# A change to a kernel

A Trainium2 kernel in Tile. Each change is traced through the code before it is run; then its result is given, and at the end why.

## The inputs

From the reference program:

~~~python
kernel_name = 'mk_conv_preact_d4_conv_nhwc96_e064d3'
~~~

The reference program's inputs, by name, type and shape:

~~~text
x: float32 [8, 64, 64, 96]
L0_conv_in_proj_w: float32 [384, 96]
L0_conv_conv_w: float32 [192, 1, 3, 3]
L0_conv_conv_b: float32 [192]
L0_conv_x_proj_w: float32 [4, 48, 192]
L0_conv_dt_proj_w: float32 [4, 192, 16]
L0_conv_dt_proj_b: float32 [4, 192]
L0_conv_A_logs: float32 [768, 16]
L0_conv_Ds: float32 [768]
L0_conv_ln_gamma: float32 [192]
L0_conv_ln_beta: float32 [192]
L0_conv_out_proj_w: float32 [96, 192]
L1_conv_in_proj_w: float32 [384, 96]
L1_conv_conv_w: float32 [192, 1, 3, 3]
L1_conv_conv_b: float32 [192]
L1_conv_x_proj_weight: float32 [4, 38, 192]
L1_conv_dt_projs_weight: float32 [4, 192, 6]
L1_conv_dt_projs_bias: float32 [4, 192]
L1_conv_A_logs: float32 [768, 16]
L1_conv_Ds: float32 [768]
L1_conv_out_norm_w: float32 [192]
L1_conv_out_norm_b: float32 [192]
L1_conv_out_proj_w: float32 [96, 192]
L2_conv_in_proj_w: float32 [384, 96]
L2_conv_conv_w: float32 [192, 1, 3, 3]
L2_conv_conv_b: float32 [192]
L2_conv_x_proj_w: float32 [4, 38, 192]
L2_conv_dt_projs_w: float32 [4, 192, 6]
L2_conv_dt_projs_b: float32 [4, 192]
L2_conv_A_logs: float32 [4, 192, 16]
L2_conv_Ds: float32 [4, 192]
L2_conv_ln_g: float32 [192]
L2_conv_ln_b: float32 [192]
L2_conv_out_proj_w: float32 [96, 192]
L3_conv_W_in: float32 [384, 96]
L3_conv_conv_w: float32 [192, 3]
L3_conv_conv_b: float32 [192]
L3_conv_W_x: float32 [38, 192]
L3_conv_W_dt: float32 [192, 6]
L3_conv_b_dt: float32 [192]
L3_conv_A_log: float32 [192, 16]
L3_conv_D: float32 [192]
L3_conv_W_out: float32 [96, 192]
~~~

## The kernel

This version passes the check below.

~~~python
from contextlib import ExitStack, contextmanager
from types import SimpleNamespace
import numpy as np
import concourse.bass as bass
import concourse.tile as tile
from concourse import mybir
from concourse._compat import with_exitstack
F32 = mybir.dt.float32
AF = mybir.ActivationFunctionType
ALU = mybir.AluOpType
PSUM = bass.MemoryType.PSUM
DRAM = bass.MemoryType.DRAM
NB, H, W, C = 8, 64, 64, 96
L = H * W
DI = 192
NS = 16
NT = 3
NJ = 8
NH = 4
CH = 512
NCH = L // CH
NB4 = 4
GROUP = 3
SEL, IDENT, GROUPS, MEAN = 0, 64, 192, 288
NEGMEAN, CEN_A, CEN_B, ONE, EPS, N_CONST = 416, 544, 672, 736, 737, 738
class Layer:
    def __init__(self, dirs, rank, order, taps, norm):
        self.dirs, self.rank, self.order, self.taps, self.norm = dirs, rank, order, taps, norm
        self.x_rows = 33 + rank if dirs == 1 else 64 + 33 + rank
        at = 0
        for name, n in (
            ("win_x", DI),
            ("win_z", DI),
            ("x_proj", min(dirs, 2) * 2 * self.x_rows),
            ("dt_w", dirs * (DI + NS)),
            ("a_log", dirs * NT * NJ),
            ("d", dirs * 2),
            ("conv_b", 2),
            ("conv_w", 2 * taps),
            ("gamma", 2),
            ("beta", 2),
            ("w_out", 2 * C),
        ):
            setattr(self, name, at)
            at += n
        self.width = at
LAYERS = [
    Layer(4, 16, "cross", 9, True),
    Layer(4, 6, "serpentine", 9, True),
    Layer(4, 6, "cross", 9, True),
    Layer(1, 6, "plain", 3, False),
]
W_MAX = max(y.width for y in LAYERS)
def pieces(order, across, c):
    o = 8 * c
    if order != "serpentine":
        if across:
            return [(lambda s: s, lambda y: y[:, :, o : o + 8].rearrange("p h w -> p w h"))]
        return [(lambda s: s, lambda y: y[:, o : o + 8, :])]
    up = slice(63 - o, 55 - o if o < 56 else None, -1)
    if not across:
        return [
            (lambda s: s[:, :, 0::2], lambda y: y[:, o : o + 8, 0::2]),
            (lambda s: s[:, :, 1::2], lambda y: y[:, up, 1::2]),
        ]
    right, left = slice(o, o + 8, 2), slice(o + 1, o + 8, 2)
    mirrored = slice(63 - o, 55 - o if o < 56 else None, -2)
    mirrored_odd = slice(62 - o, 55 - o if o < 56 else None, -2)
    even, odd = slice(0, 64, 2), slice(1, 64, 2)
    turned = "p h w -> p w h"
    return [
        (lambda s: s[:, 0::2, even], lambda y: y[:, even, right].rearrange(turned)),
        (lambda s: s[:, 1::2, even], lambda y: y[:, slice(63, None, -2), left].rearrange(turned)),
        (lambda s: s[:, 0::2, odd], lambda y: y[:, slice(62, None, -2), mirrored].rearrange(turned)),
        (lambda s: s[:, 1::2, odd], lambda y: y[:, odd, mirrored_odd].rearrange(turned)),
    ]
@contextmanager
def tables(tc, name):
    load = tc.keep_in_program_order(tc.nc.scalar.preload_act_table_set(name))
    with tc.issue_after(load.ins):
        yield
@with_exitstack
def kernel_body(ctx: ExitStack, tc: tile.TileContext, x_in, const_in, *rest):
    nc = tc.nc
    packs, convs, x_out = rest[:4], rest[4:8], rest[8]
    def pool(name, bufs, space=None):
        kind = {} if space is None else {"space": space}
        return ctx.enter_context(tc.tile_pool(name=name, bufs=bufs, **kind))
    env = SimpleNamespace(
        packs=packs,
        convs=convs,
        wts=pool("wts", 1),
        big=pool("big", 1),
        hpool=pool("h", 6),
        cpool=pool("c", 3),
        diags=pool("diag", 3),
        upool=pool("u", 4),
        deltas=pool("delta", 6),
        decays=pool("decay", 6),
        turned=pool("turned", 2),
        small=pool("small", 2),
        dram=pool("dram", 2, DRAM),
        ps_b=pool("ps_b", 2, PSUM),
        ps_y=pool("ps_y", 1, PSUM),
        ps_m=pool("ps_m", 2, PSUM),
    )
    env.const = pool("one", 1).tile([128, N_CONST], F32, name="const")
    nc.sync.dma_start(env.const, const_in)
    with tc.For_i(0, x_in.shape[0], 1) as b:
        of = x_in[bass.ds(b, 1)].rearrange("o c l -> (o c) l")
        x = load_x(tc, env, of)
        for n, ly in enumerate(LAYERS):
            if n == len(LAYERS) - 1:
                to = x_out[bass.ds(b, 1)].rearrange("o c l -> (o c) l")
            else:
                to = env.dram.tile([C, L], F32, tag="x", name=f"x_mem{n}")
            x = layer(tc, env, x, of, to, n, ly)
            of = to
def load_x(tc, env, of):
    x = [env.hpool.tile([128, L // 2], F32, tag="h", name="x")[0:C] for _ in range(2)]
    for r in range(2):
        tc.nc.sync.dma_start(x[r], of[:, r * L // 2 : (r + 1) * L // 2])
    return x
def layer(tc, env, x, x_of, x_to, n, ly):
    nc = tc.nc
    const, small, big = env.const, env.small, env.big
    sel = const[:, SEL : SEL + 64]
    ident = const[:, IDENT : IDENT + 128]
    mean_w = const[:, MEAN : MEAN + 128]
    R, K = ly.rank, ly.dirs
    XP = 33 + R
    def mm(name):
        return env.ps_m.tile([128, CH], F32, tag="mm", name=name)
    def wide(name):
        return env.ps_b.tile([128, 2 * CH], F32, tag="dbu", name=name)
    def chunk(c):
        return x[c // 4][:, c % 4 * CH : c % 4 * CH + CH]
    def piece(name):
        return env.deltas.tile([128, CH], F32, tag="delta", name=name)
    w = env.wts.tile([128, W_MAX], F32, tag="w", name=f"w{n}")[:, : ly.width]
    nc.sync.dma_start(w, env.packs[n])
    image = ly.taps == 9
    by_pe = 128 if image else DI
    taps = env.cpool.tile([C, 9 * DI], F32, tag="c", name=f"taps{n}")
    taps = taps[:, : ly.taps * by_pe].rearrange("p (t d) -> p t d", d=by_pe)
    of = env.convs[n].rearrange("(t d) -> t d", d=DI)[:, 0:by_pe]
    nc.sync.dma_start(taps, of.partition_broadcast(C))
    win_x = w[0:C, ly.win_x : ly.win_x + DI]
    d = env.wts.tile([128, 2], F32, tag="d", name=f"d{n}")
    def fold():
        of = win_x[:, 0:by_pe].unsqueeze(1).to_broadcast([C, ly.taps, by_pe])
        nc.vector.tensor_tensor(taps, taps, of, ALU.mult)
        for o, np_ in enumerate((128, 64)):
            at = ly.d + o * K
            nc.vector.tensor_reduce(
                d[0:np_, o : o + 1], w[0:np_, at : at + K], mybir.AxisListType.X, ALU.add
            )
    stats = small.tile([C, NCH, 6], F32, name="stats")
    for c in range(NCH):
        nc.vector.bn_stats(stats[:, c, :], chunk(c))
    E = mybir.EngineType
    by_hand = ExitStack()
    by_hand.enter_context(tc.manual_schedule(engines={E.PE, E.DVE, E.Activation, E.Pool}))
    mv = small.tile([C, 2], F32, name="mv")
    nc.vector.bn_aggr(mv, stats)
    groups = const[0:C, GROUPS : GROUPS + C]
    m_ps = mm("m_ps")
    nc.tensor.matmul(m_ps[0:C, 0:1], groups, mv[:, 0:1], start=True, stop=True)
    mean = small.tile([C, 1], F32, name="mean")
    nc.vector.tensor_copy(mean, m_ps[0:C, 0:1])
    off = small.tile([C, 1], F32, name="off")
    nc.vector.tensor_tensor(off, mv[:, 0:1], mean, ALU.subtract)
    var = small.tile([C, 1], F32, name="var")
    nc.vector.scalar_tensor_tensor(var, off, off, mv[:, 1:2], ALU.mult, ALU.add)
    v_ps = mm("v_ps")
    nc.tensor.matmul(v_ps[0:C, 0:1], groups, var, start=True, stop=True)
    scale = small.tile([C, 1], F32, name="scale")
    with tables(tc, "natural_log_exp_and_others"):
        nc.scalar.activation(scale, v_ps[0:C, 0:1], AF.Ln, bias=const[0:C, EPS : EPS + 1])
        nc.scalar.activation(scale, scale, AF.Exp, scale=-0.5)
        n_a = K * NT * NJ
        neg_a = env.wts.tile([128, 4 * NT * NJ], F32, tag="neg_a", name=f"neg_a{n}")[:, :n_a]
        nc.scalar.activation(neg_a, w[:, ly.a_log : ly.a_log + n_a], AF.Exp)
        nc.vector.tensor_scalar(neg_a, neg_a, -1.0, None, ALU.mult)
    shift = small.tile([C, 1], F32, name="shift")
    nc.vector.scalar_tensor_tensor(shift, mean, -1.0, scale, ALU.mult, ALU.mult)
    xn = big.tile([C, (H + 2) * (W + 2)], F32, tag="big0", name="xn")
    if image:
        xn = xn.rearrange("p (h w) -> p h w", w=W + 2)
        nc.gpsimd.memset(xn[:, 0 :: H + 1, :], 0.0)
        nc.gpsimd.memset(xn[:, 1 : H + 1, 0 :: W + 1], 0.0)
    else:
        nc.gpsimd.memset(xn[:, 0:2], 0.0)
    def norm(c):
        if image:
            to = xn[:, 1 + 8 * c : 9 + 8 * c, 1 : W + 1]
            of = chunk(c).rearrange("p (h w) -> p h w", w=W)
        else:
            to, of = xn[:, 2 + c * CH : 2 + (c + 1) * CH], chunk(c)
        nc.vector.tensor_scalar(to, of, scale, shift, ALU.mult, ALU.add)
    u_mem = [env.dram.tile([DI, L], F32, tag=f"u{o}", name=f"u{o}_{n}") for o in range(min(K, 2))]
    serpentine = ly.order == "serpentine"
    halves = [slice(0, 64), slice(64, 128)]
    widths = ((0, 128), (128, 64))
    def single(o, name):
        return env.ps_y.tile([128, CH], F32, tag=f"y{o}", name=name)
    def as_rows(ap):
        return ap.rearrange("p (h w) -> p h w", w=W)
    u0 = {
        half: [env.hpool.tile([128, L // 2], F32, tag="h", name="u0") for _ in range(2)]
        for half in (1, 0)
    }
    def u_chunk(half, c):
        return u0[half][c // 4][0 : widths[half][1], c % 4 * CH : c % 4 * CH + CH]
    def to_memory(half, c):
        d0, nd = widths[half]
        nc.sync.dma_start(u_mem[0][d0 : d0 + nd, c * CH : (c + 1) * CH], u_chunk(half, c))
    there = set()
    def activate(half, c, of, o=0):
        nd = widths[half][1]
        bias = w[64 * o : 64 * o + nd, ly.conv_b + half : ly.conv_b + half + 1]
        got, to = as_rows(of[64 * o : 64 * o + nd]), as_rows(u_chunk(half, c))
        if not serpentine:
            nc.scalar.activation(to, got, AF.Silu, bias=bias)
            to_memory(half, c)
            return
        even, odd = slice(0, W, 2), slice(1, W, 2)
        turned = as_rows(u_chunk(half, NCH - 1 - c))[:, ::-1, odd]
        nc.scalar.activation(to[:, :, even], got[:, :, even], AF.Silu, bias=bias)
        nc.scalar.activation(turned, got[:, :, odd], AF.Silu, bias=bias)
        there.add((half, c))
        if (half, NCH - 1 - c) in there:
            to_memory(half, c)
            to_memory(half, NCH - 1 - c)
    sums = {}
    def by_taps(half, both, first=0, end=ly.taps):
        d0, nd = widths[half]
        if first == 0:
            sums[half, both[0]] = mm("conv")
        p = sums[half, both[0]]
        for t in range(first, end):
            for o, c in enumerate(both):
                part = p[64 * o : 64 * o + nd]
                if image:
                    rhs = xn[:, 8 * c + t // 3 : 8 * c + t // 3 + 8, t % 3 : t % 3 + W]
                    part = as_rows(part)
                else:
                    rhs = xn[:, c * CH + t : (c + 1) * CH + t]
                nc.tensor.matmul(
                    part, taps[:, t, d0 : d0 + nd], rhs, start=t == 0, stop=t == ly.taps - 1
                )
    def close(half, c):
        p = sums.pop((half, c))
        activate(half, c, p)
        if half == 1:
            activate(half, c + 4, p, 1)
    def by_columns(half):
        d0, nd = widths[half]
        if half == 1:
            u1 = env.hpool.tile([128, L // 2], F32, tag="h", name="u1")
            parts = [u1[0:64], u1[64:128]]
        else:
            parts = [
                env.hpool.tile([128, L // 2], F32, tag="h", name="u1"),
                env.diags.tile([128, L // 2], F32, tag="diag", name="u1"),
            ]
        for v, part in enumerate(parts):
            to = part.rearrange("p (w h) -> p w h", h=H)
            for r in range(2):
                of = u0[half][r][0:nd].rearrange("p (h w) -> p w h", w=W)
                engine = nc.vector if r == 0 else nc.gpsimd
                here = slice(32 * v, 32 * v + 32)
                if serpentine:
                    left = slice(63 - 32 * v, 31 - 32 * v if v == 0 else None, -1)
                    up, down = slice(32 * r, 32 * r + 32, 2), slice(32 * r + 1, 32 * r + 32, 2)
                    engine.tensor_copy(to[:, :, up], of[:, here, 0::2])
                    engine.tensor_copy(to[:, :, down], of[:, left, 1::2])
                else:
                    engine.tensor_copy(to[:, :, 32 * r : 32 * r + 32], of[:, here, :])
            nc.sync.dma_start(u_mem[1][d0 : d0 + nd, v * L // 2 : (v + 1) * L // 2], part)
    def make_ys():
        return [big.tile([128, L], F32, tag=f"big{o}", name=f"y{o}") for o in range(2)]
    work = scans(
        tc, env, n, ly, w, u_mem, lambda half: u_chunk(half, 0), d, neg_a, make_ys, mm, wide
    )
    early = next(work)
    if not image:
        early_at = {2: early.project, 3: early.turn, 5: early.turn_back, 6: early.keep_delta}
        with tables(tc, "silu_and_others"):
            for c in (0, 4, 1, 5, 2, 6, 3, 7):
                norm(c)
                if c == 4:
                    fold()
            for at, (half, c) in enumerate(((0, 0), (1, 0), (0, 1), (0, 2))):
                by_taps(half, (c,) if half == 0 else (c, c + 4))
                close(half, c)
                if at in early_at:
                    early_at[at]()
        with tables(tc, "natural_log_exp_and_others"):
            early.softplus()
        with tables(tc, "silu_and_others"):
            for at, (half, c) in enumerate(
                ((0, 3), (0, 4), (1, 1), (0, 5), (1, 2), (0, 6), (1, 3), (0, 7)), 4
            ):
                by_taps(half, (c,) if half == 0 else (c, c + 4))
                if at in early_at:
                    early_at[at]()
                close(half, c)
                if at == 6:
                    early.load()
    else:
        for c in (0, 4, 3, 1, 5, 2, 6, 7):
            norm(c)
            if c == 5:
                fold()
        xin = big.tile([128, 2, 34, W + 2], F32, tag="big1", name="xin")
        nc.gpsimd.memset(xin[:, :, :, 0 :: W + 1], 0.0)
        nc.gpsimd.memset(xin[:, 0, 0, :], 0.0)
        nc.gpsimd.memset(xin[0:64, 1, 0, :], 0.0)
        nc.gpsimd.memset(xin[64:128, 1, 33, :], 0.0)
        def in_proj(half, rows_):
            n_, p = len(rows_[0]), wide("xin")[:, 0:CH]
            d0, nd = widths[half]
            for o, r in enumerate(rows_):
                nc.tensor.matmul(
                    as_rows(p[64 * o : 64 * o + nd, 0 : n_ * W]),
                    win_x[:, d0 : d0 + nd],
                    xn[:, r[0] + 1 : r[0] + 1 + n_, 1 : W + 1],
                    start=True,
                    stop=True,
                )
            return as_rows(p[:, 0 : n_ * W])
        def enter(half, c):
            blocks = [range(8 * c + o, 8 * c + 8 + o) for o in (0, 32)[: half + 1]]
            p = in_proj(half, blocks)
            nc.scalar.copy(xin[:, half, 1 + 8 * c : 9 + 8 * c, 1 : W + 1], p)
        def edges():
            edge = in_proj(1, (range(32, 33), range(31, 32)))
            nc.scalar.copy(xin[0:64, 1, 33:34, 1 : W + 1], edge[0:64])
            nc.scalar.copy(xin[64:128, 1, 0:1, 1 : W + 1], edge[64:128])
            nc.scalar.copy(xin[:, 0, 33:34, 1 : W + 1], in_proj(0, (range(32, 33),)))
        def tap(half, c, t):
            at = ly.conv_w + 9 * half + t
            of = xin[:, half, 8 * c + t // 3 : 8 * c + t // 3 + 8, t % 3 : t % 3 + W]
            return of, w[:, at : at + 1]
        def by_vector(half, c, bank):
            acc = env.ps_y.tile([128, CH], F32, tag=f"y{bank}", name="acc")
            sums[half, c] = acc
            for t in range(9):
                of, by = tap(half, c, t)
                if t == 0:
                    nc.vector.tensor_scalar(as_rows(acc), of, by, None, ALU.mult)
                else:
                    nc.vector.scalar_tensor_tensor(
                        as_rows(acc), of, by, as_rows(acc), ALU.mult, ALU.add
                    )
        def by_two(c, first, end):
            for t in range(first, end):
                of, by = tap(0, c, t)
                if t == 0:
                    sums[0, c] = env.decays.tile([128, CH], F32, tag="d_a", name="acc")
                    nc.scalar.activation(as_rows(sums[0, c]), of, AF.Copy, scale=by)
                else:
                    more = piece("more")
                    nc.scalar.activation(as_rows(more), of, AF.Copy, scale=by)
                    nc.gpsimd.tensor_tensor(sums[0, c], sums[0, c], more, ALU.add)
        with tables(tc, "silu_and_others"):
            enter(0, 0)
            enter(1, 0)
            edges()
            enter(0, 1)
            enter(1, 1)
            for at, (half, c) in enumerate(((1, 2), (1, 3), (0, 2), (0, 3))):
                by_two(0, 2 * at, 2 * at + 2)
                enter(half, c)
            by_two(0, 8, 9)
            by_vector(1, 0, 0)
            by_vector(1, 3, 1)
            by_taps(0, (7,))
            close(1, 0)
            by_two(1, 0, 6)
            close(0, 0)
            by_two(1, 6, 9)
            close(1, 3)
            close(0, 7)
            by_taps(0, (6,), 0, 2)
            early.project()
            by_taps(0, (6,), 2, 5)
            by_vector(1, 1, 0)
            by_two(2, 0, 3)
            early.turn()
            by_taps(0, (6,), 5, 9)
            close(1, 1)
            by_vector(1, 2, 1)
        with tables(tc, "natural_log_exp_and_others"):
            early.softplus(lambda: by_vector(0, 3, 0))
        with tables(tc, "silu_and_others"):
            close(0, 6)
            close(0, 1)
            close(1, 2)
            early.load()
            by_taps(0, (5,), 0, 5)
            by_two(2, 3, 9)
            early.turn_back()
            by_taps(0, (5,), 5, 9)
            early.keep_delta()
            close(0, 5)
            by_taps(0, (4,))
            by_columns(1)
            close(0, 3)
            close(0, 2)
            close(0, 4)
            by_columns(0)
    with tables(tc, "natural_log_exp_and_others"):
        ys = next(work)
    by_hand.close()
    y_a, y_b = ys
    x = load_x(tc, env, x_of)
    def single(o, name):
        return env.ps_y.tile([128, CH], F32, tag=f"y{o}", name=name)
    chunks = [slice(c * CH, (c + 1) * CH) for c in range(NCH)]
    if ly.norm:
        with tables(tc, "natural_log_exp_and_others"):
            neg, cen_a = const[:, NEGMEAN : NEGMEAN + 128], const[:, CEN_A : CEN_A + 128]
            cen_b = const[:, CEN_B : CEN_B + 64]
            for c in range(0, NCH, 2):
                pair = chunks[c : c + 2]
                ca, cb = wide("ca").rearrange("p (o l) -> p o l", o=2), mm("cb")
                for o, s in enumerate(pair):
                    nc.tensor.matmul(ca[:, o], cen_a, y_a[:, s], start=True, stop=False)
                    nc.tensor.matmul(ca[:, o], neg, y_b[:, s], start=False, stop=True)
                for first, weights, y in ((True, neg[:, 0:64], y_a), (False, cen_b, y_b)):
                    for s, at in zip(pair, halves):
                        nc.tensor.matmul(cb[at], weights, y[:, s], start=first, stop=not first)
                sq_b = piece("sq_b")
                nc.scalar.activation(sq_b, cb, AF.Square)
                var = [single(o, "var") for o in range(2)]
                for o in range(2):
                    sq_a = piece("sq_a")
                    nc.scalar.activation(sq_a, ca[:, o], AF.Square)
                    nc.tensor.matmul(var[o], mean_w, sq_a, start=True, stop=False)
                for o, at in enumerate(halves):
                    nc.tensor.matmul(var[o], mean_w[at], sq_b[at], start=False, stop=True)
                for o, (s, at) in enumerate(zip(pair, halves)):
                    rstd = piece("rstd")
                    nc.scalar.activation(rstd, var[o], AF.Ln, bias=const[:, EPS : EPS + 1])
                    nc.scalar.activation(rstd, rstd, AF.Exp, scale=-0.5)
                    nc.vector.tensor_tensor(y_a[:, s], ca[:, o], rstd, ALU.mult)
                    nc.vector.tensor_tensor(y_b[at, pair[0]], cb[at], rstd[at], ALU.mult)
    with tables(tc, "silu_and_others"):
        for c in range(0, NCH, 2):
            pair = chunks[c : c + 2]
            z_a, z_b = wide("z_a").rearrange("p (o l) -> p o l", o=2), mm("z_b")
            xcs = []
            for o in range(2):
                xc = env.decays.tile([128, CH], F32, tag="d_a", name="xc")[0:C]
                nc.gpsimd.tensor_scalar(xc, chunk(c + o), scale, shift, ALU.mult, ALU.add)
                xcs.append(xc)
                at = ly.win_z
                nc.tensor.matmul(z_a[:, o], w[0:C, at : at + 128], xc, start=True, stop=True)
            for xc, at in zip(xcs, halves):
                z_w = w[0:C, ly.win_z + 128 : ly.win_z + DI]
                nc.tensor.matmul(z_b[at], z_w, xc, start=True, stop=True)
            of_b = y_b[:, pair[0]]
            if not ly.norm:
                of_b = mm("whole")
                for s, at in zip(pair, halves):
                    nc.tensor.matmul(of_b[at], sel, y_b[:, s], start=True, stop=True)
            gates = []
            for z, of, half in (
                (z_a[:, 0], y_a[:, pair[0]], 0),
                (z_a[:, 1], y_a[:, pair[1]], 0),
                (z_b, of_b, 1),
            ):
                gate = piece("gate")
                nc.scalar.activation(gate, z, AF.Silu)
                if ly.norm:
                    nc.vector.tensor_scalar(
                        of,
                        of,
                        w[:, ly.gamma + half : ly.gamma + half + 1],
                        w[:, ly.beta + half : ly.beta + half + 1],
                        ALU.mult,
                        ALU.add,
                    )
                nc.vector.tensor_tensor(gate, gate, of, ALU.mult)
                gates.append(gate)
            outs = [single(o, "out")[0:C] for o in range(2)]
            at = ly.w_out
            for o in range(2):
                nc.tensor.matmul(outs[o], w[:, at : at + C], gates[o], start=True, stop=False)
            for o, rows_ in enumerate(halves):
                nc.tensor.matmul(
                    outs[o], w[rows_, at + C : at + 2 * C], gates[2][rows_], start=False, stop=True
                )
            for o in range(2):
                nc.vector.tensor_tensor(chunk(c + o), chunk(c + o), outs[o], ALU.add)
            if c % 4 == 2:
                half = slice(c // 4 * L // 2, (c // 4 + 1) * L // 2)
                nc.sync.dma_start(x_to[:, half], x[c // 4])
    return x
def scans(tc, env, n, ly, w, u_mem, u_first, d, neg_a, make_ys, mm, wide):
    nc = tc.nc
    const, small = env.const, env.small
    sel = const[:, SEL : SEL + 64]
    ident = const[:, IDENT : IDENT + 128]
    R, K = ly.rank, ly.dirs
    XP = 33 + R
    RS, SL = 6, 24
    def mem(tag, k, rows):
        return env.dram.tile([rows, L], F32, tag=tag, name=f"{tag}{k}_{n}", bufs=2)
    c_mem = {k: mem("cm", k, NS) for k in range(min(K, 2))}
    x_mem = {k: mem("xm", k, XP) for k in range(2, K)}
    c_mem.update(x_mem)
    walk = []
    for k in [0, 2, 1, 3][:K]:
        walk += [(k, c) for c in (range(NCH - 1, -1, -1) if k >= 2 else range(NCH))]
    n_s = len(walk) * RS
    us, dbls, cs, diags, turned, rests, deltas = {}, {}, {}, {}, {}, {}, {}
    inputs, decays, hs, states, sums = {}, {}, {}, {}, {}
    def place(s):
        i, r = divmod(s, RS)
        return i, r // NT, r % NT
    banks = {}
    def bank(i, name, part=0):
        if i > 0:
            return mm(name)
        if part == 0:
            banks[name] = wide(name)
        return banks[name][:, part * CH : part * CH + CH]
    def u_of(i, half):
        return u_first(half) if i == 0 else us[i][0 : (128, 64)[half], half, :]
    def load_u(i):
        if i >= len(walk):
            return
        k, c = walk[i]
        u = env.upool.tile([128, 2, CH], F32, tag="u", name="u")
        s = slice(c * CH, (c + 1) * CH)
        nc.sync.dma_start(u[:, 0, :], u_mem[k % 2][0:128, s])
        nc.sync.dma_start(u[0:64, 1, :], u_mem[k % 2][128:DI, s])
        us[i] = u
    def project(i, half):
        k = walk[i][0]
        if k >= 2:
            return
        if half == 0:
            dbls[i] = bank(i, "x_dbl")[0 : ly.x_rows]
        at = ly.x_proj + (k * 2 + half) * ly.x_rows
        u = u_of(i, half)
        at = w[0 : u.shape[0], at : at + ly.x_rows]
        nc.tensor.matmul(dbls[i], at, u, start=half == 0, stop=half == 1)
    def keep_x_dbl(i):
        k, c = walk[i]
        if k >= 2:
            return
        s = slice(c * CH, (c + 1) * CH)
        x_dbl = small.tile([128, CH], F32, tag="x_dbl", name="x_dbl")[0 : ly.x_rows]
        nc.scalar.activation(x_dbl, dbls[i], AF.Identity, bias=const[0 : ly.x_rows, ONE : ONE + 1])
        nc.sync.dma_start(c_mem[k][:, s], x_dbl[0:NS])
        if K > 1:
            nc.sync.dma_start(x_mem[k + 2][:, s], x_dbl[64 : 64 + XP])
        dbls[i] = x_dbl[0:XP]
    def load_x_dbl(i):
        if i >= len(walk):
            return
        k, c = walk[i]
        if k < 2:
            return
        x_dbl = small.tile([128, CH], F32, tag="x_dbl", name="x_dbl")[0:XP]
        nc.sync.dma_start(x_dbl, x_mem[k][:, c * CH : (c + 1) * CH])
        dbls[i] = x_dbl
    def spread_c(i, g):
        k, c = walk[i]
        t = env.cpool.tile([128, NH, CH], F32, tag="c", name="c")
        for half in range(2):
            n0 = half * NJ + g * NH
            of = c_mem[k][n0 : n0 + NH, c * CH : (c + 1) * CH]
            nc.sync.dma_start(t[64 * half : 64 * half + 64], of.partition_broadcast(64))
        cs[i, g] = t
    def block(b, ap):
        return ap[:, b::NB4]
    def turn_v(i, e, b):
        if e == 0 and b == 0:
            for name in ("delta_t", "du_t"):
                turned[i, name] = env.turned.tile([128, NB4, DI], F32, tag=name, name=name)
        if b == 0:
            v = bank(i, "v", e)[:, 0 : 2 * (DI + NS)]
            turned[i, e, "v"] = v.rearrange("p (b d) -> p b d", b=2)
        at = ly.dt_w + walk[i][0] * (DI + NS)
        nc.tensor.matmul(
            turned[i, e, "v"][:, b],
            block(2 * e + b, dbls[i]),
            w[0:XP, at : at + DI + NS],
            start=True,
            stop=True,
        )
    def turn_u(i, e, b):
        if b == 0:
            to = bank(i, "u_t", e)[:, 0 : 2 * DI]
            turned[i, e, "u"] = to.rearrange("p (b d) -> p b d", b=2)
        to, b_ = turned[i, e, "u"], 2 * e + b
        nc.tensor.transpose(to[:, b, 0:128], block(b_, u_of(i, 0)), ident)
        nc.tensor.transpose(to[:, b, 128:DI], block(b_, u_of(i, 1)), ident[0:64, 0:64])
    def softplus(i, e, part):
        v = turned[i, e, "v"]
        if part == 0:
            rests[i, e] = env.turned.tile([128, 2, DI], F32, tag="rest", name="rest")
            nc.scalar.activation(rests[i, e], v[:, :, 0:DI], AF.Abs)
        elif part == 1:
            nc.scalar.activation(rests[i, e], rests[i, e], AF.Exp, scale=-1.0)
        else:
            nc.scalar.activation(rests[i, e], rests[i, e], AF.Ln, bias=1.0)
    def keep_b(i, e):
        bt = small.tile([128, 2, NS], F32, tag="bt", name="bt", bufs=4)
        nc.scalar.copy(bt, turned[i, e, "v"][:, :, DI:])
        turned[i, e, "b"] = bt
    def delta_of(i, e):
        nc.vector.scalar_tensor_tensor(
            turned[i, "delta_t"][:, 2 * e : 2 * e + 2],
            turned[i, e, "v"][:, :, 0:DI],
            0.0,
            rests.pop((i, e)),
            ALU.max,
            ALU.add,
        )
    def du_of(i, e):
        here = slice(2 * e, 2 * e + 2)
        nc.vector.tensor_tensor(
            turned[i, "du_t"][:, here], turned[i, "delta_t"][:, here], turned[i, e, "u"], ALU.mult
        )
    def diagonal(i, b):
        if b == 0:
            diags[i, 0] = env.diags.tile([128, NB4, NH, 64, 2], F32, tag="diag", name="diag")
        of = turned[i, b // 2, "b"][:, b % 2, 0:NJ].rearrange("p (q j) -> p q j", j=2)
        nc.gpsimd.tensor_tensor(
            diags[i, 0][:, b],
            sel.unsqueeze(1).unsqueeze(3).to_broadcast([128, NH, 64, 2]),
            of.unsqueeze(2).to_broadcast([128, NH, 64, 2]),
            ALU.mult,
        )
    def diagonals(i, first, n_):
        if first == 0:
            diags[i, 1] = env.diags.tile([128, NB4, NH, 64, 2], F32, tag="diag", name="diag")
        for q in range(first, first + n_):
            b, q = divmod(q, NJ)
            nc.scalar.activation(
                diags[i, 1][:, b, q // 2, :, q % 2],
                sel,
                AF.Copy,
                scale=turned[i, b // 2, "b"][:, b % 2, NJ + q : NJ + q + 1],
            )
    def diagonals_of_first():
        diags[0, 1] = env.diags.tile([128, NB4, NH, 64, 2], F32, tag="diag", name="diag")
        for b in range(NB4):
            of = turned[0, b // 2, "v"][:, b % 2, DI + NJ :].rearrange("p (q j) -> p q j", j=2)
            nc.vector.tensor_tensor(
                diags[0, 1][:, b],
                sel.unsqueeze(1).unsqueeze(3).to_broadcast([128, NH, 64, 2]),
                of.unsqueeze(2).to_broadcast([128, NH, 64, 2]),
                ALU.mult,
            )
    def turn_back(i, o, part):
        if part == 0:
            deltas[i, "ps", o] = bank(i, "delta_ps", o)
        for b in (2 * part, 2 * part + 1):
            of = turned[i, "delta_t"][:, b]
            for half in range(o + 1):
                to = deltas[i, "ps", o][64 * half : 64 * half + 128 // (o + 1)]
                of_ = of[:, 0:128] if o == 0 else of[:, 128:DI]
                nc.tensor.matmul(block(b, to), of_, ident, start=True, stop=True)
    def keep_delta(i, t):
        delta = env.deltas.tile([128, CH], F32, tag="delta", name="delta")
        if t == 2:
            nc.scalar.copy(delta, deltas[i, "ps", 1])
        else:
            for half in range(2):
                of = deltas[i, "ps", 0][64 * t : 64 * t + 64]
                nc.scalar.copy(delta[64 * half : 64 * half + 64], of)
        deltas[i, t] = delta
    def enter(q):
        s, pair = divmod(q, 2)
        if not 0 <= s < n_s:
            return
        i, g, t = place(s)
        p = wide("dbu")
        to = p.rearrange("p (e l b j) -> p e b l j", e=2, b=NB4, j=2)
        du, diag = turned[i, "du_t"], diags[i, g]
        for b in range(NB4):
            for e in range(2):
                rows = slice(64 * e, 64 * e + 64)
                for half in range(2):
                    nc.tensor.matmul(
                        to[64 * half : 64 * half + 64, e, b],
                        du[rows, b, 64 * t : 64 * t + 64],
                        diag[rows, b, 2 * half + pair],
                        start=True,
                        stop=True,
                    )
        inputs[q] = p
    def decay(m):
        s, m4 = divmod(m, NH)
        if not 0 <= s < n_s:
            return
        i, g, t = place(s)
        d_a = env.decays.tile([128, CH], F32, tag="d_a", name="d_a")
        at = (walk[i][0] * NT + t) * NJ + g * NH + m4
        nc.scalar.activation(d_a, deltas[i, t], AF.Exp, scale=neg_a[:, at : at + 1])
        decays[m] = d_a
    def scan(m):
        s, m4 = divmod(m, NH)
        i, g, t = place(s)
        back, first = walk[i][0] >= 2, i % NCH == 0
        if m % (NCH * NT * NJ) == 0:
            states[i // NCH] = small.tile([128, NT * NJ], F32, tag="state", name="state")
        if m4 == 0:
            hs[s] = env.hpool.tile([128, NH, CH], F32, tag="h", name="h")
        flow = slice(None, None, -1) if back else slice(None)
        j = t * NJ + g * NH + m4
        p = inputs[m // 2].rearrange("p (l j) -> p l j", j=2)[:, :, m % 2]
        nc.vector.tensor_tensor_scan(
            hs[s][:, m4, flow],
            decays.pop(m)[:, flow],
            p[:, flow],
            0.0 if first else states[i // NCH][:, j : j + 1],
            ALU.mult,
            ALU.add,
        )
    def keep(s):
        i, g, t = place(s)
        at = t * NJ + g * NH
        last = 0 if walk[i][0] >= 2 else CH - 1
        nc.scalar.copy(states[i // NCH][:, at : at + NH], hs[s][:, :, last])
    def read_out(s):
        i, g, t = place(s)
        nc.gpsimd.tensor_tensor(hs[s], hs[s], cs[i, g], ALU.mult)
    def add_up(i, e):
        g, e = divmod(e, 6)
        if g == 0 and e == 0:
            sums[i] = [env.ps_y.tile([128, CH], F32, tag=f"y{o}", name=f"y{o}_ps") for o in range(2)]
        s = i * RS + g * NT
        if e < 4:
            work = [(0, 0, s, e), (0, 1, s + 1, e)]
        else:
            work = [(1, 0, s + 2, e - 4), (1, 1, s + 2, e - 2)]
        for o, half, of, state in work:
            nc.tensor.matmul(
                sums[i][o][64 * half : 64 * half + 64],
                sel,
                hs[of][:, state, :],
                start=g == 0 and e in (0, 4),
                stop=g == 1 and e in (3, 5),
                skip_group_check=True,
            )
    def close_sums(i, o):
        k, c = walk[i]
        p, y = sums[i][o].rearrange("p (o i) -> p o i", i=W), ys[o]
        y = y.rearrange("p (h w) -> p h w", w=W)
        u_ = us[i][:, o, :].rearrange("p (o i) -> p o i", i=W)
        for of, there in pieces(ly.order, k % 2 == 1, c):
            u, of, there = of(u_), of(p), there(y)
            if k % 2 == 1:
                of = of.rearrange("p w h -> p h w")
                there = there.rearrange("p w h -> p h w")
            if k == 0:
                np_ = (128, 64)[o]
                nc.vector.scalar_tensor_tensor(
                    there[0:np_], u[0:np_], d[0:np_, o : o + 1], of[0:np_], ALU.mult, ALU.add
                )
                if o == 1:
                    nc.scalar.copy(there[64:128], of[64:128])
            else:
                nc.vector.tensor_tensor(there, there, of, ALU.add)
    plan = {
        0: [(load_u, 2)],
        1: [(keep_x_dbl, 1)],
        2: [(turn_v, 1, 0, 0)],
        3: [(turn_v, 1, 0, 1)],
        4: [(keep_b, 1, 0), (softplus, 1, 0, 0)],
        5: [(softplus, 1, 0, 1)],
        6: [(softplus, 1, 0, 2), (diagonal, 1, 0), (turn_u, 1, 0, 0), (spread_c, 1, 0)],
        7: [(turn_u, 1, 0, 1)],
        8: [(delta_of, 1, 0)],
        9: [(turn_v, 1, 1, 0)],
        10: [(diagonal, 1, 1), (turn_v, 1, 1, 1), (close_sums, -1, 0)],
        11: [(keep_b, 1, 1), (softplus, 1, 1, 0)],
        12: [(softplus, 1, 1, 1), (du_of, 1, 0)],
        13: [(softplus, 1, 1, 2), (turn_u, 1, 1, 0), (diagonal, 1, 2)],
        14: [(turn_u, 1, 1, 1), (close_sums, -1, 1)],
        16: [(delta_of, 1, 1), (spread_c, 1, 1)],
        17: [(turn_back, 1, 0, 0), (diagonal, 1, 3)],
        18: [(turn_back, 1, 0, 1), (du_of, 1, 1)],
        19: [(keep_delta, 1, 0), (load_x_dbl, 2)],
        20: [(turn_back, 1, 1, 0), (keep_delta, 1, 1)],
        21: [(turn_back, 1, 1, 1)],
        22: [(project, 2, 0)],
        23: [(project, 2, 1), (keep_delta, 1, 2)],
    }
    done = 0
    for slot, n_ in (
        *((10, 2), (14, 2), (15, 3), (16, 2), (17, 3), (18, 2), (21, 2), (22, 2)),
        *((24, 2), (25, 1), (26, 2), (27, 2), (28, 1), (29, 1), (30, 1), (31, 2), (32, 2)),
    ):
        plan.setdefault(slot % SL, []).append((diagonals, 1 - slot // SL, done, n_))
        done += n_
    def first_project():
        project(0, 0)
        project(0, 1)
        keep_x_dbl(0)
        for g in range(2):
            spread_c(0, g)
    def first_turn():
        for do in (turn_v, turn_u):
            for e in range(2):
                for b in range(2):
                    do(0, e, b)
    def first_softplus(between=lambda: None):
        for e in range(2):
            keep_b(0, e)
        for b in range(NB4):
            diagonal(0, b)
        for e in range(2):
            for part in range(3):
                softplus(0, e, part)
        between()
        for e in range(2):
            delta_of(0, e)
            du_of(0, e)
        diagonals_of_first()
    def first_back():
        for o in range(2):
            for part in range(2):
                turn_back(0, o, part)
    def first_delta():
        for t in range(NT):
            keep_delta(0, t)
    def first_load():
        for i in range(2):
            load_u(i)
    yield SimpleNamespace(
        project=first_project,
        turn=first_turn,
        softplus=first_softplus,
        turn_back=first_back,
        keep_delta=first_delta,
        load=first_load,
    )
    ys = make_ys()
    for m in range(-4, (len(walk) + 1) * SL):
        i, slot = divmod(m, SL)
        s = m // NH
        if m % NH == 0 and 0 <= s - 1 < n_s:
            keep(s - 1)
            read_out(s - 1)
        if m % 2 == 0:
            enter(m // 2 + 1)
        if 0 <= m < NH * n_s:
            scan(m)
        decay(m + 4)
        if slot % 2:
            of, e = divmod(m - 13, SL)
            if 0 <= of < len(walk):
                add_up(of, e // 2)
        for do, ahead, *rest in plan.get(slot, ()):
            if 0 < i + ahead < len(walk) or do == close_sums and i + ahead == 0:
                do(i + ahead, *rest)
    yield ys
def constants():
    a = np.zeros((128, N_CONST), np.float32)
    for p in range(128):
        a[p, SEL + p % 64] = 1
        a[p, IDENT + p] = 1
    a[32, ONE] = a[96, ONE] = 1
    for p in range(C):
        g = GROUPS + p // GROUP * GROUP
        a[p, g : g + GROUP] = 1 / GROUP
    a[:, MEAN : MEAN + 128] = 1 / DI
    a[:, NEGMEAN : NEGMEAN + 128] = -1 / DI
    a[:, CEN_A : CEN_A + 128] = np.eye(128) - 1 / DI
    a[:, CEN_B : CEN_B + 64] = np.tile(np.eye(64), (2, 1)) - 1 / DI
    a[:, EPS] = 1e-5
    return a
def pack(ly, conv_w, win, conv_b, x_proj, dt_w, dt_b, a_log, d, w_out, gamma=None, beta=None):
    K, R = ly.dirs, ly.rank
    XP = 33 + R
    a = np.zeros((128, ly.width), np.float32)
    a[0:C, ly.win_x : ly.win_x + DI] = win[:DI].T
    a[0:C, ly.win_z : ly.win_z + DI] = win[DI:].T
    x_proj = x_proj.reshape(K, R + 2 * NS, DI)
    for k in range(K):
        w = x_proj[k].T
        at = ly.x_proj + k % 2 * 2 * ly.x_rows + k // 2 * 64
        for half, rows in enumerate((slice(0, 128), slice(128, DI))):
            to = a[0 : len(w[rows]), at + half * ly.x_rows : at + half * ly.x_rows + XP]
            to[:, 0:NS] = w[rows, R + NS :]
            to[:, NS : 2 * NS] = w[rows, R : R + NS]
            to[:, 33:] = w[rows, :R]
        at = ly.dt_w + k * (DI + NS)
        a[32, at : at + DI] = dt_b.reshape(K, DI)[k]
        a[33:XP, at : at + DI] = dt_w.reshape(K, DI, R)[k].T
        for half in range(2):
            for j in range(NJ):
                a[NS + half * NJ + j, at + DI + j // NH * NJ + half * NH + j % NH] = 1
    a_log = a_log.reshape(K * NT, 64, 2, NJ).transpose(2, 1, 0, 3).reshape(128, -1)
    a[:, ly.a_log : ly.a_log + K * NT * NJ] = a_log
    d = d.reshape(K, DI)
    a[:, ly.d : ly.d + K] = d[:, :128].T
    a[0:64, ly.d + K : ly.d + 2 * K] = d[:, 128:].T
    conv_w = conv_w.reshape(DI, ly.taps)
    a[:, ly.conv_w : ly.conv_w + ly.taps] = conv_w[:128]
    for p in (0, 64):
        a[p : p + 64, ly.conv_w + ly.taps : ly.conv_w + 2 * ly.taps] = conv_w[128:]
    for v, at in ((conv_b, ly.conv_b), (gamma, ly.gamma), (beta, ly.beta)):
        if v is not None:
            a[:, at] = v[:128]
            a[0:64, at + 1] = a[64:128, at + 1] = v[128:]
    a[:, ly.w_out : ly.w_out + C] = w_out[:, :128].T
    for p in (0, 64):
        a[p : p + 64, ly.w_out + C : ly.w_out + 2 * C] = w_out[:, 128:].T
    return a
_NAMES = [
    ("L0_conv_", "in_proj_w conv_b x_proj_w dt_proj_w dt_proj_b A_logs Ds out_proj_w ln_gamma ln_beta"),
    ("L1_conv_", "in_proj_w conv_b x_proj_weight dt_projs_weight dt_projs_bias A_logs Ds out_proj_w out_norm_w out_norm_b"),
    ("L2_conv_", "in_proj_w conv_b x_proj_w dt_projs_w dt_projs_b A_logs Ds out_proj_w ln_g ln_b"),
    ("L3_conv_", "W_in conv_b W_x W_dt b_dt A_log D W_out"),
]
def layouts(inputs):
    arrays = {"x": inputs["x"].reshape(-1, L, C).transpose(0, 2, 1), "const": constants()}
    for n, (ly, (pre, names)) in enumerate(zip(LAYERS, _NAMES)):
        arrays[f"pack{n}"] = pack(
            ly, inputs[pre + "conv_w"], *(inputs[pre + s] for s in names.split())
        )
    for n, (ly, (pre, _)) in enumerate(zip(LAYERS, _NAMES)):
        arrays[f"conv{n}"] = inputs[pre + "conv_w"].reshape(DI, ly.taps).T.reshape(-1)
    return {f"in_{k}_dram": np.ascontiguousarray(v) for k, v in arrays.items()}
def kernel(**inputs):
    import concourse.bacc as bacc
    from concourse.bass_utils import run_bass_kernel_spmd as run
    inputs = {k: np.asarray(v) for k, v in inputs.items()}
    nc = bacc.Bacc("TRN2", target_bir_lowering=False, num_devices=1)
    arrays = layouts(inputs)
    args = [
        nc.dram_tensor(k, v.shape, mybir.dt.from_np(v.dtype), kind="ExternalInput").ap()
        for k, v in arrays.items()
    ]
    shape = arrays["in_x_dram"].shape
    args.append(nc.dram_tensor("out_0_dram", shape, F32, kind="ExternalOutput").ap())
    with tile.TileContext(nc) as tc:
        kernel_body(tc, *args)
    r = run(nc, [arrays], core_ids=[0])
    got = r.results[0]["out_0_dram"]
    return np.ascontiguousarray(got.transpose(0, 2, 1)).reshape(inputs["x"].shape)
~~~

## The check

Each version is built for the chip and then run in the instruction-level simulator with its race detector on. The run must end, and the outputs must be finite and agree with the reference within bounds. A version can fail by a data race, a semaphore race, a deadlock, NaN or inf, wrong values, a read of memory that it has not written, or a refusal by the build. The simulator fills memory that was never written with NaN and refuses most reads of bytes that still belong to an earlier tile. Tile gives a tile its slot at its first write; tiles of one tag take their slots in the order in which the code first writes them, while other ready work may be reordered; a deadlock over slots is found when the kernel is built.

## Change 1, to the kernel above

~~~diff
--- before.py
+++ after.py
@@ -717,7 +717,7 @@
         flow = slice(None, None, -1) if back else slice(None)
         j = t * NJ + g * NH + m4
         p = inputs[m // 2].rearrange("p (l j) -> p l j", j=2)[:, :, m % 2]
-        nc.vector.tensor_tensor_scan(
+        (nc.gpsimd if m % 24 == 5 else nc.vector).tensor_tensor_scan(
             hs[s][:, m4, flow],
             decays.pop(m)[:, flow],
             p[:, flow],
~~~

### Trace

1. The diff has one hunk, in `scan(m)`. The engine of `tensor_tensor_scan` becomes `nc.gpsimd` when `m % 24 == 5` and stays `nc.vector` otherwise. The operands are unchanged: output `hs[s][:, m4, flow]` (pool `h`, tag `h`, tile [128, 4, 512]), input `decays.pop(m)[:, flow]` (pool `decay`, tag `d_a`), input `p[:, flow]` taken from `inputs[m // 2]`, and an initial value of `0.0` or `states[i // NCH][:, j : j + 1]` (tag `state`). No tag, shape or index changes.

2. Is the new branch taken? The loop is `for m in range(-4, (len(walk) + 1) * SL):` with `if 0 <= m < NH * n_s: scan(m)`. For layer 0, K = 4, so `walk` has 4 × 8 = 32 entries, `n_s` = 32 × 6 = 192 and `NH * n_s` = 768. The condition holds at m = 5, 29, ..., 749, which is 32 scans. Layers 1 and 2 give the same count. Layer 3 has K = 1, 8 entries, `n_s` = 48 and a bound of 192, so m = 5, 29, ..., 173, which is 8 scans. These are static Python loops, so the first GpSimd scan is traced at m = 5 of layer 0.

3. The trips by hand. At m = 5: s = 1, m4 = 1, `place(1)` gives i = 0, g = 0, t = 1, so j = 8 + 0 + 1 = 9. `first` is true and the initial value is the immediate `0.0`. The input is `inputs[2]`, column parity 1. At m = 389: s = 97, m4 = 1, i = 16, `walk[16]` = (1, 0), `first` is true again, input `inputs[194]`. At m = 749: s = 187, i = 31, direction 3, `flow` reversed, initial value `states[3][:, 9:10]`, input `inputs[374]`. Every affected trip reads `inputs[q]` with q = 12 i + 2.

4. Which memory holds each operand at m = 5? `hs[1]` comes from `env.hpool.tile(...)`, `decays[5]` from `env.decays.tile(...)`, and `states` from `small.tile(...)`. These pools are made by `pool(name, bufs)` with no space, so they are SBUF and legal for GpSimd. `inputs[2]` is set in `enter(q)` by `p = wide("dbu")` and `inputs[q] = p`. `wide` returns `env.ps_b.tile([128, 2 * CH], F32, tag="dbu", name=name)`, and the pool is `ps_b=pool("ps_b", 2, PSUM)`. The tile is 1024 fp32 per partition, 4096 bytes, two banks of PSUM.

5. Does anything copy that tile into SBUF before the scan? `enter(2)` is called at m = 2 through `enter(m // 2 + 1)`. It fills `p` with 4 × 2 × 2 = 16 calls of `nc.tensor.matmul(to[64 * half : 64 * half + 64, e, b], ...)`, and matmul output goes to PSUM only. In `scan`, the line `p = inputs[m // 2].rearrange("p (l j) -> p l j", j=2)[:, :, m % 2]` is a strided view of the same tile, 512 elements at step 2. There is no copy between the two, so the GpSimd instruction carries a PSUM tensor input.

6. Is that operand legal on the new engine? The Trainium skill, "PSUM — Partial Sum Buffer", states that GpSimd has neither a read nor a write port to PSUM, and that any GpSimd instruction with a PSUM operand fails the back end's verifier. The Trainium skill, "GPSIMD Engine Reference", lists PSUM access as none. The call names `nc.gpsimd` explicitly, so no engine choice is left that could route the scan elsewhere. The instruction at m = 5 breaks a hardware rule that is enforced at build time. Whether GpSimd has a scan instruction at all, the Trainium skill does not say; a missing one would also stop the build.

7. The remaining places, briefly. The neighbours on the GpSimd queue are `read_out(0)`, traced at m = 4 on `hs[0]`, and `read_out(1)` at m = 8 on `hs[1]`. The second reads what the scan wrote, on the same partitions, and comes later in code order. `keep(1)` on ScalarE reads `hs[1][:, :, last]` at m = 8; Tile tracks that read after write on the tile and places the semaphore.

8. Is any data unwritten or any slot wait circular? `decay(5)` is traced at m = 1 and `enter(2)` at m = 2, both before the scan. `hs[1]` is first written by the VectorE scan at m = 4. The `dbu` slot of `inputs[2]` is needed again by `enter(4)` at m = 6, after its readers at m = 4 and m = 5. Each wait points back to an earlier m, so no cycle forms. Space is unchanged.

9. Weighing. One fault was found and it is certain on every schedule: a GpSimd instruction reads the PSUM tile `dbu`, first at m = 5 of layer 0. It is met during the build, before any simulation, so races, NaN or wrong values cannot come first. The forecast is that the build refuses the kernel.

Verdict before the run: the build refuses it (chance of passing: 2 in 100).

### Result

The version was refused by the build.

~~~text
ValueError: I-638: Engine Pool is invalid for TensorScalarPtr instruction. Must be DVE. A tensor_tensor_scan runs only on the Vector engine (DVE), and the compiler refuses the program. Use nc.vector.tensor_tensor_scan
  line 117, in kernel_body: x = layer(tc, env, x, of, to, n, ly)
  line 415, in layer: ys = next(work)
  line 857, in scans: scan(m)
  line 720, in scan: (nc.gpsimd if m % 24 == 5 else nc.vector).tensor_tensor_scan(
~~~

## Trying a fix

The message says that Pool is invalid for the instruction that `tensor_tensor_scan` lowers to, and that only DVE may run it. Its line 720 is the changed line: `m % 24 == 5` first holds at m = 5 of layer 0, so `nc.gpsimd` issues that scan. Step 6 named the PSUM operand as the certain fault and left the missing instruction open; both stand in the way. A repair that keeps Pool at work here can give it legal elementwise work on SBUF while DVE keeps the recurrence. Contracting neighbouring positions does that: the pair has decay a1·a0 and input a1·b0 + b1, DVE scans 256 pairs instead of 512 positions, and Pool fills the others with a·h + b. The PSUM input `p` must first be copied to SBUF by ScalarE. No other printed scan names Pool.

~~~diff
--- before.py
+++ after.py
@@ -718,5 +718,37 @@
         j = t * NJ + g * NH + m4
         p = inputs[m // 2].rearrange("p (l j) -> p l j", j=2)[:, :, m % 2]
-        (nc.gpsimd if m % 24 == 5 else nc.vector).tensor_tensor_scan(
+        if m % 24 == 5:
+            pool, a, h = nc.gpsimd, decays.pop(m), hs[s][:, m4, :]
+            nc.scalar.copy(h, p)
+            t_ = env.decays.tile([128, CH], F32, tag="d_a", name="pairs")
+            n2 = CH // 2
+            e0, o0 = (1, 0) if back else (0, 1)
+            ev, od = slice(e0, CH, 2), slice(o0, CH, 2)
+            pool.tensor_tensor(t_[:, 0:n2], a[:, od], h[:, ev], ALU.mult)
+            pool.tensor_tensor(t_[:, 0:n2], t_[:, 0:n2], h[:, od], ALU.add)
+            pool.tensor_tensor(a[:, od], a[:, od], a[:, ev], ALU.mult)
+            od_flow = slice(CH - 2, None, -2) if back else od
+            pairs_flow = slice(n2 - 1, None, -1) if back else slice(0, n2)
+            nc.vector.tensor_tensor_scan(
+                h[:, od_flow],
+                a[:, od_flow],
+                t_[:, pairs_flow],
+                0.0 if first else states[i // NCH][:, j : j + 1],
+                ALU.mult,
+                ALU.add,
+            )
+            low, high = slice(1, CH - 2, 2), slice(2, CH, 2)
+            later, before = (low, high) if back else (high, low)
+            more = t_[:, n2 : CH - 1]
+            pool.tensor_tensor(more, a[:, later], h[:, before], ALU.mult)
+            pool.tensor_tensor(h[:, later], h[:, later], more, ALU.add)
+            if not first:
+                at = CH - 1 if back else 0
+                head, more = slice(at, at + 1), t_[:, CH - 1 : CH]
+                state = states[i // NCH][:, j : j + 1]
+                pool.tensor_tensor(more, a[:, head], state, ALU.mult)
+                pool.tensor_tensor(h[:, head], h[:, head], more, ALU.add)
+            return
+        nc.vector.tensor_tensor_scan(
             hs[s][:, m4, flow],
             decays.pop(m)[:, flow],
~~~

Every scan is now on DVE, and Pool sees only SBUF operands. The last position of either direction is in the scanned half, so `keep` reads the right state. The scratch borrows one of the six `d_a` slots: three later decays, the current one, the scratch and the next decay make six, with waits pointing backward. Remaining risks are the stepped reversed views, rounding of the regrouped products and that tighter slot rotation; each looks small. Chance of passing: 86 in 100.

The patched version passed the check.

The run confirms that the patch cures the fault for the check, on a build and a simulation only, not on a chip. Pool keeps elementwise work around each of the 104 scans and fills every second position, but the scan instruction itself is back on DVE, over 256 pairs. Given up are the direct PSUM read, which becomes a ScalarE copy, and one `d_a` slot for the scratch; DVE now also waits for Pool's pair products. The copy need not be made by ScalarE, as the text before the patch says: DVE can read PSUM too. The copy was not tested alone.

## Why change 1 failed

The rule that decides the case comes from the message: the scan exists only on the Vector engine. Before the change every scan was issued by `nc.vector`, which also may read one tensor input from PSUM, so `p` was legal there. The second fault is the one in step 6, that Pool has no access to PSUM. A refusal on that ground was not run. In the patched version no Pool instruction names `p`.

On a chip. The build refuses this version, so no program exists and nothing reaches a chip.

The trace in hindsight. The outcome, a refusal by the build, was forecast, but by a cause other than the reported one. Steps 6 and 9 blamed the PSUM operand `dbu`; the message objects to the instruction itself on Pool. Step 6 left open whether GpSimd has a scan, and the message settles it.

Step 7 is false: "The neighbours on the GpSimd queue are `read_out(0)` ... and `read_out(1)` at m = 8". The next GpSimd compute instruction in code order is `diagonal(1, 0)`, traced at m = 6 from `plan` slot 6. The counts 768, 749, 173, 194 and 374 recount correctly.

To carry over. When a change moves an instruction from `nc.vector` to `nc.gpsimd`, check first that the instruction exists on that engine (`tensor_tensor_scan` is DVE only), then follow each operand to its pool to see whether it lies in PSUM.
